# A change to a kernel

A Trainium2 kernel in raw Bass. Each change is traced through the code before it is run; then its result is given, and at the end why.

## The inputs

The reference program's inputs, by name, type and shape:

~~~text
x: float32 [1, 512, 512]
ctx_1024: float32 [1, 8192, 512]
itok_BxS_0_4095: int32 [1, 512]
itok_BxS2_1_4095: int32 [1, 8192]
L0_xattn_W_q: float32 [512, 512]
L0_xattn_b_q: float32 [512]
L0_xattn_W_kv: float32 [512, 1024]
L0_xattn_b_kv: float32 [1024]
L0_xattn_W_o: float32 [512, 512]
L0_xattn_b_o: float32 [512]
L0_attn_w_qkv: float32 [512, 1536]
L0_attn_w_o: float32 [512, 512]
L0_attn_log_scale: float32 [16]
L0_ffn_router_w: float32 [32, 512]
L0_ffn_router_bias: float32 [32]
L0_ffn_gate_w: float32 [32, 128, 512]
L0_ffn_up_w: float32 [32, 128, 512]
L0_ffn_down_w: float32 [32, 512, 128]
L0_ffn_sgate_w: float32 [512, 512]
L0_ffn_sup_w: float32 [512, 512]
L0_ffn_sdown_w: float32 [512, 512]
~~~

## The kernel

This version passes the check below. Parts that the changes do not touch are left out, as marked.

~~~python
import math
from contextlib import ExitStack
import concourse.bass as bass
from concourse import mybir
F32 = mybir.dt.float32
F32R = mybir.dt.float32r
I32 = mybir.dt.int32
ALU = mybir.AluOpType
ACT = mybir.ActivationFunctionType
AX = mybir.AxisListType.X
T = 512
D = 512
NKEY = 8192
NCH = 16
NE = 36
SCALE = 1.0 / math.sqrt(32.0)
EPS = 1e-5
MAGIC = 12582912.0
INV2PI = 0.15915494309189535
P2A = 6.28125
P2B = 0.0019350051879882812
P2C = 3.019915981956753e-07
HALF_PI = 1.5707963267948966
NEG = -1.0e30
class Engine:
    def __init__(self, e, sem):
        self.e, self.sem, self.n, self.seen = e, sem, 0, {}
    def wait(self, *marks):
        for m in marks:
            if m is None:
                continue
            if isinstance(m, list):
                self.wait(*m)
                continue
            sem, value = m
            if self.seen.get(id(sem), 0) < value:
                self.e.wait_ge(sem, value)
                self.seen[id(sem)] = value
    def sig(self, ins):
        self.n += 1
        ins.then_inc(self.sem, 1)
        return (self.sem, self.n)
    def last(self):
        return (self.sem, self.n) if self.n else None
class Lane:
    def __init__(self, sem):
        self.sem, self.n = sem, 0
    def dma(self, q, out, in_):
        out, in_ = (a.bitcast(F32) if a.dtype == F32R else a for a in (out, in_))
        q.e.dma_start(out, in_).then_inc(self.sem, 16)
        self.n += 16
        return (self.sem, self.n)
def build(nc, A, out):
    top = ExitStack()
    with top:
        def sem(name):
            return top.enter_context(nc.semaphore(name))
        PE = Engine(nc.tensor, sem("pe_done"))
        DV = Engine(nc.vector, sem("dve_done"))
        AC = Engine(nc.scalar, sem("act_done"))
        PL = Engine(nc.gpsimd, sem("pool_done"))
        SP = Engine(nc.sync, sem("sp_done"))
        lanes = []
        def lane(name):
            lanes.append(Lane(sem(name)))
            return lanes[-1]
        def stack():
            st = ExitStack()
            def sb(name, shape, dt=F32):
                return st.enter_context(nc.sbuf_tensor(name, shape, dt))
            return st, sb
        def barrier(but=()):
            marks = [x.last() for x in (PE, DV, AC, PL)] + [(l.sem, l.n) for l in lanes if l.n and l not in but]
            for x in (PE, DV, AC, PL, SP):
                x.wait(marks)
        def split(src, hi, lo, ready, free=None, lo_engine=None):
            AC.wait(ready, free)
            m = AC.sig(nc.scalar.copy(hi, src))
            x = lo_engine or DV
            x.wait(ready, free, m)
            return x.sig(x.e.tensor_tensor(lo, src, hi.bitcast(F32), ALU.subtract))
        def mm3(o, lh, ll, rh, rl, nk, first=True, last=True, between=None):
            for k in range(nk):
                for i, (a_, b_) in enumerate(((lh, rh), (lh, rl), (ll, rh))):
                    ins = nc.tensor.matmul(o, a_(k), b_(k), start=first and k + i == 0,
                                           stop=last and k == nk - 1 and i == 2)
                    if between and k + i < nk + 1:
                        between()
            return ins
        kscr = nc.dram_tensor("kscr", (4, NCH, 2, 128, 512), F32, kind="Internal").ap()
        vscr = nc.dram_tensor("vscr", (4, NCH, 128, 512), F32, kind="Internal").ap()
        cscr = nc.dram_tensor("cscr", (8, 2, 2, 16, 2, 512), F32, kind="Internal").ap()
        qscr = nc.dram_tensor("qscr", (4, 128, 4, 512), F32, kind="Internal").ap()
        wscr = nc.dram_tensor("wscr", (NE, 512), F32, kind="Internal").ap()
        PS = top.enter_context(nc.psum_tensor("PS", [128, 8, 512], F32))
        base, sbp = stack()
        ident = sbp("ident", [128, 128])
        cst = sbp("cst", [128, 48])
        ones = sbp("ones", [128, 32])
        X = sbp("X", [128, 4, 512])
        st6 = sbp("st6", [128, 4, 6])
        mv = sbp("mv", [128, 4, 2])
        rstd = sbp("rstd", [128, 4])
        epst = sbp("epst", [128, 1])
        hpi = sbp("hpi", [128, 1])
        l_c = lane("l_const")
        l_a = lane("l_a")
        l_b = lane("l_b")
        l_w = lane("l_w")
        t_const = l_c.dma(SP, ident[:, :], A["c_ident"])
        t_const = l_c.dma(SP, cst[:, :], A["cst"])
        t_x = l_a.dma(SP, X[:, :, :], A["x"].rearrange("o (t p) d -> p (o t) d", p=128))
        t_ones = DV.sig(nc.vector.memset(ones[:, :], 1.0))
        DV.sig(nc.vector.memset(hpi[:, :], HALF_PI))
        t_eps = DV.sig(nc.vector.memset(epst[:, :], EPS))
        def warm(n, bank):
            for i in range(n):
                nc.tensor.matmul(PS[:, bank, 0:128], ident[:, :], ident[:, :], start=True, stop=True)
        def normalize(src, xn, t, ready):
            DV.wait(ready)
            m = DV.sig(nc.vector.bn_stats(st6[:, t, :], src[:, t, :]))
            DV.wait(m)
            m = DV.sig(nc.vector.bn_aggr(mv[:, t, :], st6[:, t, :]))
            AC.wait(m, t_eps)
            m = AC.sig(nc.scalar.activation(rstd[:, t:t + 1], mv[:, t, 1:2], ACT.Sqrt, bias=epst[:, 0:1]))
            DV.wait(m)
            m = DV.sig(nc.vector.reciprocal(rstd[:, t:t + 1], rstd[:, t:t + 1]))
            DV.wait(m)
            return DV.sig(nc.vector.tensor_scalar(xn[:, t, :], src[:, t, :], mv[:, t, 0:1], rstd[:, t:t + 1],
                                                  ALU.subtract, ALU.mult))
        def transpose_tile(xn, hT, lT, t, ready):
            PE.wait(ready, t_const)
            for c in range(4):
                ins = nc.tensor.transpose(PS[:, 4 + t, c * 128:(c + 1) * 128], xn[:, t, c * 128:(c + 1) * 128], ident[:, :])
            cols = slice(t * 128, (t + 1) * 128)
            return split(PS[:, 4 + t, :].rearrange("p (c n) -> p c n", c=4), hT[:, :, cols], lT[:, :, cols], PE.sig(ins))
        def transpose_split(blk, hT, lT, ready, free=None):
            PE.wait(ready, t_const, free)
            tr = []
            for c in range(4):
                for t in range(4):
                    ins = nc.tensor.transpose(PS[:, c, t * 128:(t + 1) * 128], blk(t, c), ident[:, :])
                tr.append(PE.sig(ins))
            done = []
            for c in range(4):
                done.append(split(PS[:, c, :], hT[:, c, :], lT[:, c, :], tr[c], free))
            return done
        cross, sbc = stack()
        nm = sbc("nm", [128, 16, 4])
        R = [sbc(f"R{i}", [128, 4, 512], F32R) for i in range(4)]
        cs2 = sbc("cs2", [128, 2, 4, 512])
        two, sbt = stack()
        Wh = sbt("Wh", [128, 4, 1024], F32R)
        Wl = sbt("Wl", [128, 4, 1024], F32R)
        khd = [sbt(f"khd{i}", [128, 4, 768], F32R) for i in range(2)]
# ... lines 156 to 164 left out
        def write_parts(q, ln, parts, first=0):
            for i, p_ in enumerate(parts):
                m_ = ln.dma(q, qscr[first + i], p_[:, :, :])
            return m_
        def Qs(p_, ix, cols=slice(0, 512)):
            x_ = (Wh, Wl)[ix // 8]
            o_ = ix % 8 * 512
            return x_[p_, o_ // 1024, o_ % 1024 + cols.start:o_ % 1024 + cols.stop]
# ... lines 173 to 175 left out
        kr = [sbx(f"kr{i}", [128, 4, 512]) for i in range(2)]
# ... lines 177 to 182 left out
        wq, wk, wv, xn, qsw = y[0], vo[0], kr[1], ks, ks
# ... lines 184 to 196 left out
        m = AC.sig(nc.scalar.copy(wqh[:, :, :], wq[:, :, :]))
        PL.wait(t_wq, m)
        t_wqs = PL.sig(nc.gpsimd.tensor_tensor(wql[:, :, :], wq[:, :, :], wqh[:, :, :].bitcast(F32), ALU.subtract))
        PE.wait(t_const)
        warm(22, 7)
        t_n = [normalize(X, xn, t, t_x) for t in range(4)]
        t_q = [transpose_tile(xn, xh, xl, t, t_n[t]) for t in range(4)]
        t_wks = split(wk[:, :, :], Wh[:, :, 0:512], Wl[:, :, 0:512], t_wk)
        t_wvs = split(wv[:, :, :], Wh[:, :, 512:1024], Wl[:, :, 512:1024], t_wv, None, PL)
        DV.wait(tp, t_const)
        m = DV.sig(nc.vector.tensor_copy(ang[:, :], posi))
        DV.wait(m)
# ... lines 209 to 214 left out
        for part in (P2A, P2B, P2C):
# ... lines 216 to 219 left out
        t_ang = m
        l_t = lane("l_table")
        l_y = lane("l_y")
        SP.wait(t_wqs)
        t_y0 = l_y.dma(SP, y[0][:, :, :], A["y"][0].rearrange("p (k n) -> p k n", k=4))
        t_y0s = split(y[0][:, :, :], yh[0][:, :, :], yl[0][:, :, :], t_y0, None, PL)
        PE.wait(t_q, t_wqs)
# ... lines 227 to 233 left out
        def swap(q, ln, dst, src):
            for r in range(0, 128, 32):
                ln.dma(q, dst[r:r + 16, :, :], src[r + 16:r + 32, :, :])
                m_ = ln.dma(q, dst[r + 16:r + 32, :, :], src[r:r + 16, :, :])
            return m_
# ... lines 239 to 262 left out
        def query_parts():
            t_qs = split(qe[:, :, :], qh[:, :, :], ql[:, :, :], t_qrot)
            SP.wait(t_qs)
            return t_qs, write_parts(SP, l_q, (qh, ql))
# ... lines 267 to 274 left out
        bank = [0, ev[2:4]]
        k_use[-1] = t_qp
        slot, events = [0], {}
        def at_slot(n, fn, *a_):
            events.setdefault(n, []).append((fn, a_))
        def tick():
            for fn, a_ in events.pop(slot[0], []):
                fn(*a_)
            slot[0] += 1
        def load_y(c):
            if c < NCH:
                SP.wait(yhm.get(c - 1), ylm.get(c - 1))
                yin[c] = l_y.dma(SP, y[0][:, :, :], A["y"][c].rearrange("p (k n) -> p k n", k=4))
        def load_cs(c):
            if c < NCH:
                SP.wait(ropes_done.get(c - 2))
                for r in range(0, 128, 32):
                    csm[c] = l_cs[c % 2].dma(SP, cs[c % 2][r:r + 32, :, :],
                                             cscr[c // 2, c % 2].rearrange("s f t n -> (s f) t n"))
        def y_high(c, k):
            AC.wait(yin[c], k_use.get(c - 2))
            yhm[c] = AC.sig(nc.scalar.copy(yh[c % 2][:, k, :], y[0][:, k, :]))
        def y_low(c):
            PL.wait(yin[c], k_use.get(c - 2), yhm[c])
            ylm[c] = PL.sig(nc.gpsimd.tensor_tensor(yl[c % 2][:, :, :], y[0][:, :, :], yh[c % 2][:, :, :].bitcast(F32),
                                                    ALU.subtract))
            load_y(c + 1)
# ... lines 302 to 316 left out
        def key_high(c, g):
            x_ = khd[c % 2]
            AC.wait(ropes[c][g], max_last.get(c - 2), kh_out.get(c - 2))
            khm[c, g] = AC.sig(nc.scalar.copy(x_[:, g, 0:512], kr[c % 2][:, g, :]))
            DV.wait(ropes[c][g], max_last.get(c - 2))
            khd_m[c, g] = DV.sig(nc.vector.tensor_tensor(x_[:, g, 512:768], kr[c % 2][:, g, 0:256], kr[c % 2][:, g, 256:512],
                                                         ALU.subtract))
        def key_low(c):
            PL.wait(khm[c, 3], kl_out.get(c - 1))
            kl_m[c] = PL.sig(nc.gpsimd.tensor_tensor(kl[:, :, :], kr[c % 2][:, :, :], kh[c % 2][:, :, :].bitcast(F32),
                                                     ALU.subtract))
            SP.wait(khm[c, 3])
            kh_out[c] = l_ko.dma(SP, kscr[:, c, 0].rearrange("g p n -> p g n"), kh[c % 2][:, :, :])
            SP.wait(kl_m[c])
            kl_out[c] = l_ko.dma(SP, kscr[:, c, 1].rearrange("g p n -> p g n"), kl[:, :, :])
        def score_pairs(c, g, qp, which, left, right):
            for t in range(2):
                qt = 2 * qp + t
                for hd in range(4):
                    rows = slice(32 * hd, 32 * hd + 32)
                    keys = slice(256, 512) if hd // 2 == which else slice(512, 768)
                    o = PS[:, 2 * (left if hd // 2 == which else right) + hd % 2, t * 256:(t + 1) * 256]
                    ins = nc.tensor.matmul(o, qh[rows, g, qt * 128:(qt + 1) * 128], khd[c % 2][rows, g, keys],
                                           start=True, stop=True)
            return PE.sig(ins)
        def relu(i, b, m):
            AC.wait(m)
            return AC.sig(nc.scalar.activation(rel[i][:, :, :, :],
                                               PS[:, 2 * b:2 * b + 2, :].rearrange("p j (t n) -> p j t n", t=2), ACT.Relu))
        def larger(c, g, qp, hp, i, b, *marks):
            DV.wait(*marks)
            for j in range(2):
                for t in range(2):
                    m = DV.sig(nc.vector.tensor_tensor_reduce(
                        out=rel[i][:, j, t, :], in0=PS[:, 2 * b + j, t * 256:(t + 1) * 256], in1=rel[i][:, j, t, :],
                        scale=1.0, scalar=NEG, op0=ALU.add, op1=ALU.max,
                        accum_out=mpart[:, 4 * (2 * hp + j) + g, 2 * qp + t, c:c + 1]))
            return m
        def maxima_1(c, i):
            g, qp = i // 2, i % 2
            r = [(cycle[0] + j) % 3 for j in range(3)]
            PE.wait(t_qsplit, khm[c, g], khd_m[c, g], maxfree[r[0]], maxfree[r[1]])
            m = score_pairs(c, g, qp, 0, r[0], r[1])
            half[c, i] = r, relu(0, r[1], m)
        def maxima_2(c, i):
            g, qp = i // 2, i % 2
            r, t_r = half.pop((c, i))
            cycle[0] += 1
            PE.wait(maxfree[r[2]], t_r)
            max_last[c] = m = score_pairs(c, g, qp, 1, r[1], r[2])
            maxfree[r[2]] = t_l = relu(1, r[2], m)
            maxfree[r[1]] = larger(c, g, qp, 1, 0, r[1], m, t_r)
            maxfree[r[0]] = larger(c, g, qp, 0, 1, r[0], t_l)
# ... lines 370 to 375 left out
        NB = 4 * NCH
        kin, vin, qk_use, pv_use = {}, {}, {}, {}
        def load_k(n):
            if n >= NB:
                return
            g, c = n // NCH, n % NCH
            i = n % 3
            SP.wait(pv_use.get(n - 3), qk_use.get(n - 3))
            for row, part in ((0, 0), (32, 0), (64, 1)):
                kin[n] = l_k[i].dma(SP, kp[i][row:row + 32, :, :], kscr[g, c, part].rearrange("(h p) n -> p h n", h=4))
            vin[n] = l_v[i].dma(SP, vt[i], vscr[g, c].rearrange("p (j n) -> p j n", j=4))
        yin[1], yhm[0], ylm[0] = t_y1, t_y0s, t_y0s
        SP.wait(t_cscr)
        load_cs(0)
        load_cs(1)
        PE.wait(ev, t_wks, t_wvs)
        AC.wait(t_wks, t_wvs)
        def at(u, m, fn, *a_):
            at_slot(12 * u + m, fn, *a_)
        for c in range(NCH):
# ... lines 396 to 406 left out
        for c in range(NCH):
            kev[c] = []
            for u in range(8):
# ... lines 410 to 412 left out
                H, L = yh[c % 2], yl[c % 2]
# ... lines 414 to 425 left out
                if u < 4:
                    AC.wait(kl_m.get(c - 2))
                    m = AC.sig(nc.scalar.activation(kr[c % 2][:, u, :], PS[:, 6 + b, :], ACT.Identity,
                                                    bias=cst[:, 12 + u:13 + u]))
                    kev[c].append(m)
                else:
                    AC.wait(v_out.get(c - 1))
                    m = AC.sig(nc.scalar.copy(vo[0][:, :, (u - 4) * 128:(u - 3) * 128],
                                              PS[:, 6 + b, :].rearrange("p (g n) -> p g n", g=4)))
# ... lines 435 to 443 left out
        for i, w_ in enumerate((0, 1, 0)):
# ... lines 445 to 449 left out
        load_k(1)
        PL.wait(max_last[NCH - 2], kl_out[NCH - 1])
        for i in range(2):
            PL.sig(nc.gpsimd.memset(kp[i][96:97, :, :].bitcast(F32), 1.0))
# ... lines 454 to 460 left out
        P = [sb2(f"P{i}", [128, 4, 512]) for i in range(4)]
        acc = [[sb2(f"acc{g}{i}", [128, 4, 512]) for i in range(2)] for g in range(2)]
        rec = sb2("rec", [128, 512])
        on = [sb2(f"on{i}", [128, 512]) for i in range(2)]
# ... lines 465 to 467 left out
        ex = sb2("ex", [128, 4])
        for qt in range(4):
# ... lines 470 to 476 left out
        for j, x_ in enumerate((Wh, Wl)):
# ... lines 478 to 482 left out
        def pool(ins):
            m_ = PL.sig(ins)
            PL.wait(m_)
            return m_
# ... lines 487 to 498 left out
        Pfree, expm, accm = {}, {}, {}
        O, DEN = PS[:, 6, :], PS[:, 7, :]
        dfree = None
        total = NB * 4
        PE.wait(t_qst, t_qmx, t_k1, t_ones)
        accfree = [None, None]
        final = {}
        def on_pe(kt):
            return kt % 8 == 7
        def denominators(g):
            PE.wait(accm[64 * g + 62], accm[64 * g + 61])
            for i in range(2):
                for hd in range(4):
                    ins = nc.tensor.matmul(PS[32 * hd:32 * hd + 32, 7, :], ones[:, :], acc[g % 2][i][:, hd, :],
                                           start=False, stop=i == 1)
            accfree[g % 2] = final[g] = PE.sig(ins)
        def outputs(g):
            DV.wait(final[g])
            m_ = DV.sig(nc.vector.reciprocal(rec[:, :], DEN))
            DV.wait(m_, onm[g])
            free = m_
            o = on[g % 2]
            m_ = DV.sig(nc.vector.tensor_tensor(o[:, :], o[:, :], rec[:, :], ALU.mult))
            DV.wait(m_)
            m_ = DV.sig(nc.vector.tensor_scalar(o[:, :], o[:, :], cst[:, 16 + g:17 + g], None, ALU.add))
            DV.wait(m_)
            m_ = DV.sig(nc.vector.tensor_copy(R[0][:, g, :], o[:, :]))
            DV.wait(m_)
            return free, DV.sig(nc.vector.tensor_tensor(R[1][:, g, :], o[:, :], R[0][:, g, :].bitcast(F32), ALU.subtract))
        onm = {}
        def scores(p):
            s, pr = p // 2, p % 2
            n, j = s // 4, s % 4
            g = s // 64
            b = p % 3
            PE.wait(kin[n], spfree[b])
            for i in range(2):
                hd = 2 * pr + i
                ins = nc.tensor.matmul(PS[:, 2 * b + i, :], kp[n % 3][0:97, hd, j * 128:(j + 1) * 128],
                                       Qs(slice(0, 97), 4 * hd + g), start=True, stop=True)
            m = PE.sig(ins)
            if j == 3:
                qk_use[n] = m
            AC.wait(m, Pfree.get(s - 4), accm.get(s - 4))
            expm[s, pr] = spfree[b] = AC.sig(nc.scalar.activation(
                P[s % 4][:, 2 * pr:2 * pr + 2, :], PS[:, 2 * b:2 * b + 2, :], ACT.Exp, scale=SCALE))
        def add_up(s):
# ... lines 546 to 550 left out
            before = [q for q in range(s - 1, s - 5, -1) if q >= 0 and not on_pe(q)][1] if nth >= 2 else None
            DV.wait(expm[s, 0], expm[s, 1])
            if nth < 2:
                DV.wait(accfree[g % 2], t_wos if g == 1 else None)
                accm[s] = DV.sig(nc.vector.tensor_copy(a[:, :, :], P[s % 4][:, :, :]))
            else:
                DV.wait(accm[before])
                accm[s] = DV.sig(nc.vector.tensor_tensor(a[:, :, :], a[:, :, :], P[s % 4][:, :, :], ALU.add))
        def values(z):
            n, j = z // 4, z % 4
            g, kt = z // 64, z % 64
            PE.wait(vin[n], expm[z, 0], expm[z, 1])
            if kt == 0:
                PE.wait(onm.get(g - 1))
            for hd in range(4):
                ins = nc.tensor.matmul(PS[32 * hd:32 * hd + 32, 6, :], vt[n % 3][:, j, 32 * hd:32 * hd + 32],
                                       P[z % 4][:, hd, :], start=kt == 0, stop=kt == 63)
            if kt == 63:
                m = PE.sig(ins)
                AC.wait(m)
                onm[g] = AC.sig(nc.scalar.copy(on[g % 2][:, :], O))
            if on_pe(kt):
                if kt == 7:
                    PE.wait(dfree)
                for hd in range(4):
                    ins = nc.tensor.matmul(PS[32 * hd:32 * hd + 32, 7, :], ones[:, :], P[z % 4][:, hd, :],
                                           start=kt == 7, stop=False)
            Pfree[z] = pv_use[n] = PE.sig(ins)
            if j == 3:
                load_k(n + 3)
        load_k(2)
        queue, turn = [], 0
# ... lines 583 to 600 left out
        for z in queue:
            values(z)
        denominators(3)
        dfree, t_ot = outputs(3)
        PE.wait(expm[total - 1, 0], expm[total - 1, 1])
        warm(26, 0)
        barrier()
        s2.close()
        two.close()
        me, sbe = stack()
        W = [sbe(f"We{i}", [128, 1536]) for i in range(3)]
# ... lines 612 to 616 left out
        sq, sbq = stack()
        V2 = sbq("V2", [128, 4, 512])
        QK = [[sbq(f"QK{i}{w_}", [128, 4, 512], F32R) for w_ in "hl"] for i in range(2)]
        def project(extra, xn, hT, lT, between=None):
            if extra is not None:
                for qt in range(4):
                    m_ = DV.sig(nc.vector.tensor_tensor(X[:, qt, :], X[:, qt, :], extra, ALU.add))
                DV.wait(m_)
            norm, done = [], []
            for qt in range(6):
                if qt < 4:
                    PE_m = PE.sig(mm3(PS[:, qt, :], lambda k: R[0][:, k, qt * 128:(qt + 1) * 128],
                                      lambda k: R[1][:, k, qt * 128:(qt + 1) * 128],
                                      lambda k: R[2][:, k, :], lambda k: R[3][:, k, :], 4))
                    DV.wait(PE_m)
                    m_ = DV.sig(nc.vector.tensor_tensor(X[:, qt, :], X[:, qt, :], PS[:, qt, :], ALU.add))
                    norm.append(normalize(X, xn, qt, m_))
                if qt >= 4:
                    warm(6, 7)
                if qt >= 2:
                    done.append(transpose_tile(xn, hT, lT, qt - 2, norm[qt - 2]))
            return done, PE_m
        sz, sbw = stack()
        bo = W[0][:, 0:512]
        xn2 = sbw("xn2", [128, 4, 512])
        qk = [sbw(f"qk{i}", [128, 4, 512]) for i in range(2)]
        w3 = [qk[0], qk[1], V2]
        xsw = [xn2, sbw("xsw", [128, 4, 512])]
        idr = sbw("idr", [128, 128], F32R)
        onr = sbw("onr", [128, 128], F32R)
# ... lines 647 to 649 left out
        mxz = [sbw(f"mxz{i}", [128, 4, 128]) for i in range(2)]
        nmz = [sbw(f"nmz{i}", [128, 512], F32R) for i in range(2)]
        sw, sbv = stack()
        w3h = [sbv(f"w3h{i}", [128, 4, 512], F32R) for i in range(2)] + [R[2]]
        w3l = [sbv(f"w3l{i}", [128, 4, 512], F32R) for i in range(2)] + [R[3]]
        t = l_c.dma(SP, bo, A["b_o"].to_broadcast([128, 512]))
        DV.wait(t)
        t_mask = l_m.dma(SP, mask, A["c_mask"])
        l_w3 = [lane(f"l_w3{i}") for i in range(3)]
        t_w3 = [l_w3[p_].dma(SP, w3[p_][:, :, :], A["w_qkv"].rearrange("(k p) n -> p k n", p=128)[:, :, p_ * 512:(p_ + 1) * 512])
                for p_ in range(3)]
        AC.wait(t_ang2)
        m = AC.sig(nc.scalar.activation(cs2[:, 0, :, :], cs2[:, 1, :, :], ACT.Abs))
        AC.wait(m, t_eps)
        AC.sig(nc.scalar.activation(cs2[:, 1, :, :], cs2[:, 1, :, :], ACT.Sin))
        t_sin = AC.sig(nc.scalar.activation(cs2[:, 0, :, :], cs2[:, 0, :, :], ACT.Sin, scale=-1.0, bias=hpi[:, 0:1]))
        def split_w3(p_, free=None):
            return split(w3[p_][:, :, :], w3h[p_][:, :, :], w3l[p_][:, :, :], t_w3[p_], free, PL)
        t_ws = [split_w3(0)]
        t_xT, t_used = project(bo, xn2, R[0], R[1])
        t_ws += [split_w3(1), split_w3(2, t_used)]
        DV.wait(t_sin)
        t_cs2 = DV.sig(nc.vector.tensor_scalar(cs2[:, 1, :, :], cs2[:, 1, :, :], cst[:, 20:21], None, ALU.mult))
        for i in range(2):
            t_mxz = PL.sig(nc.gpsimd.memset(mxz[i][:, :, :], 0.0))
        AC.wait(t_const)
        AC.sig(nc.scalar.copy(idr[:, :], ident[:, :]))
        AC.sig(nc.scalar.activation(onr[:, :], ident[:, :], ACT.Identity, scale=0.0, bias=1.0))
# ... lines 678 to 681 left out
        def rotate(part, g):
            x, y_ = qk[part][:, g, :], xsw[part][:, g, :]
            DV.wait(evs[part][g], t_cs2, t_xT)
            a_ = DV.sig(nc.vector.stream_shuffle(y_, x, halves))
            DV.wait(a_)
            a_ = DV.sig(nc.vector.tensor_tensor(x, x, cs2[:, 0, g, :], ALU.mult))
            b_ = DV.sig(nc.vector.tensor_tensor(y_, y_, cs2[:, 1, g, :], ALU.mult))
            DV.wait(a_, b_)
            rot[part, g] = DV.sig(nc.vector.tensor_tensor(x, x, y_, ALU.add))
        def parts(part, g):
            AC.wait(rot[part, g])
            hi[part, g] = AC.sig(nc.scalar.copy(QK[part][0][:, g, :], qk[part][:, g, :]))
        def low_part(part, g):
            DV.wait(hi[part, g], rot[part, g])
            hl2[part, g] = DV.sig(nc.vector.tensor_tensor(QK[part][1][:, g, :], qk[part][:, g, :],
                                                          QK[part][0][:, g, :].bitcast(F32), ALU.subtract))
        rows = [slice(32 * hd, 32 * hd + 32) for hd in range(4)]
        mred, t_nmt, t_nmz, st_use = {}, {}, {}, {}
        pairfree = [None] * 4
        turn = [0]
        def row_maxima(g, qt, hp, b):
            w = 128 * (qt + 1)
            PE.wait(hi[0, g], hi[1, g], pairfree[b], t_mkr)
            for hd in (2 * hp, 2 * hp + 1):
                nc.tensor.matmul(PS[:, 2 * b + hd % 2, 0:w], QK[0][0][rows[hd], g, qt * 128:(qt + 1) * 128],
                                 QK[1][0][rows[hd], g, 0:w], start=True, stop=False)
            for hd in (2 * hp, 2 * hp + 1):
                ins = nc.tensor.matmul(PS[:, 2 * b + hd % 2, w - 128:w], idr[:, :], mkr[:, 0:128], start=False, stop=True)
            DV.wait(PE.sig(ins), t_nmt.get(g - 2), t_mxz)
            pairfree[b] = mred[g] = DV.sig(nc.vector.tensor_reduce(
                mxz[g % 2][:, qt, 64 * hp:64 * hp + 64:32], PS[:, 2 * b:2 * b + 2, 0:w], AX, ALU.max, negate=True))
        early = [(g, qt, hp) for g in range(2) for qt in (3, 2, 1, 0) for hp in range(2)]
        def between_values():
            if slots[0] >= 18 and slots[0] % 3 == 2 and early:
                row_maxima(*early.pop(0), turn[0] % 2)
                turn[0] += 1
            slots[0] += 1
        slots = [0]
        for part in range(3):
            PE.wait(t_ws[part], t_xT)
            evs[part] = []
            for u in range(4):
# ... lines 724 to 731 left out
                              lambda k: R[0][:, k, :], lambda k: R[1][:, k, :], 4)
                else:
                    ins = mm3(o, lambda k: R[0][:, k, u * 128:(u + 1) * 128], lambda k: R[1][:, k, u * 128:(u + 1) * 128],
                              lambda k: w3h[2][:, k, :], lambda k: w3l[2][:, k, :], 4, between=between_values)
                AC.wait(PE.sig(ins), t_ws[part])
                if part == 0:
                    ins = nc.scalar.mul(qk[0][:, u, :], o, SCALE)
# ... lines 739 to 743 left out
                    if u:
                        parts(part, u - 1)
                        low_part(part, u - 1)
                if part == 2:
                    between_values()
            if part < 2:
                parts(part, 3)
                low_part(part, 3)
        t_v = evs[2]
# ... lines 753 to 756 left out
        t_rw = l_r.dma(SP, rb[:, :], A["router_b"].to_broadcast([128, 32]))
        SP.wait(t_mkr, t_v)
        for e in range(3):
            l_e[e].dma(SP, W[e][:, :], A["w_e"][e])
# ... lines 761 to 763 left out
        rc = [sb4(f"rc{i}", [128, 512]) for i in range(2)]
        oc = [sb4(f"oc{i}", [128, 512]) for i in range(2)]
        pairfree[2], pairfree[3] = evs[2][1], evs[2][3]
        def shifts(g):
            b = 2
            PE.wait(mred[g], pairfree[b])
            for qt in range(4):
                ins = nc.tensor.transpose(PS[:, 2 * b, qt * 128:(qt + 1) * 128], mxz[g % 2][:, qt, :], ident[:, :])
            t_nmt[g] = PE.sig(ins)
            AC.wait(t_nmt[g], st_use.get(g - 2))
            pairfree[b] = t_nmz[g] = AC.sig(nc.scalar.copy(nmz[g % 2][:, :], PS[:, 2 * b, :]))
        pfree, ex2, bursts = {}, {}, []
        def scores(g, j):
            n = len(bursts)
            bursts.append((g, j))
            w = 512 - 128 * j
            bs = (0, 1)
            PE.wait(t_nmz[g], hl2[0, g], hl2[1, g], pairfree[0], pairfree[1])
            o = [PS[:, 2 * bs[hd // 2] + hd % 2, 0:w] for hd in range(4)]
            for i, (kp_, qp_) in enumerate(((0, 0), (1, 0), (0, 1))):
                for hd in range(4):
                    nc.tensor.matmul(o[hd], QK[1][kp_][rows[hd], g, j * 128:(j + 1) * 128],
                                     QK[0][qp_][rows[hd], g, 128 * j:512], start=i == 0, stop=False)
            for hd in range(4):
                nc.tensor.matmul(o[hd], onr[rows[hd], :], nmz[g % 2][rows[hd], 128 * j:512], start=False, stop=False)
            for hd in range(4):
                ins = nc.tensor.matmul(o[hd][:, 0:128], idr[:, :], mkr[:, 128:256], start=False, stop=True)
                if hd % 2:
                    st_use[g] = m = PE.sig(ins)
                    b = bs[hd // 2]
                    AC.wait(m, pfree.get(n - 3))
                    pairfree[b] = ex2[n] = AC.sig(nc.scalar.activation(
                        Pt[n % 3][:, hd - 1:hd + 1, 0:w], PS[:, 2 * b:2 * b + 2, 0:w], ACT.Exp))
        t_at, oc_free, t_wos = {}, {}, []
        def values(n):
            g, j = bursts[n]
            w = 512 - 128 * j
            PE.wait(ex2[n], oc_free.get(g - 1), pairfree[3])
            for hd in range(4):
                nc.tensor.matmul(PS[rows[hd], 6, 128 * j:512], V2[:, j, 128 * g + 32 * hd:128 * g + 32 * hd + 32],
                                 Pt[n % 3][:, hd, 0:w], start=j == 0, stop=j == 3)
            for hd in range(4):
                ins = nc.tensor.matmul(PS[rows[hd], 7, 128 * j:512], ones[:, :], Pt[n % 3][:, hd, 0:w],
                                       start=j == 0, stop=j == 3)
            pfree[n] = m = PE.sig(ins)
            if j == 3:
                AC.wait(m, t_at.get(g - 2))
                c_ = AC.sig(nc.scalar.copy(oc[g % 2][:, :], PS[:, 6, :]))
                DV.wait(m)
                r_ = DV.sig(nc.vector.reciprocal(rc[g % 2][:, :], PS[:, 7, :]))
                oc_free[g] = [c_, r_]
                DV.wait(c_, r_)
                m = DV.sig(nc.vector.tensor_tensor(oc[g % 2][:, :], oc[g % 2][:, :], rc[g % 2][:, :], ALU.mult))
                t_at[g] = split(oc[g % 2][:, :], R[0][:, g, :], R[1][:, g, :], m)
        for i, x_ in enumerate(early):
            row_maxima(*x_, i % 4 if i < len(early) - 4 else i % 3)
        shifts(0)
        late = {g: [(g + 2, qt, hp) for qt in (0, 1, 2, 3) for hp in range(2)] for g in range(2)}
        for g in range(4):
            for j in range(4):
                scores(g, j)
                n = len(bursts) - 1
                if j == 1 and g < 3:
                    shifts(g + 1)
                if g < 2:
                    row_maxima(*late[g][2 * j], 2)
                if n:
                    values(n - 1)
                if g < 2:
                    row_maxima(*late[g][2 * j + 1], 2)
                if g == 2:
                    t_wos.append(split(qk[0][:, j, :], R[2][:, j, :], R[3][:, j, :], t_wo, t_v, PL))
            if g == 2:
                t_rws = split(rw[:, :, :], rwh[:, :, :], rwl[:, :, :], t_rw)
        values(15)
        PE.wait(list(t_at.values()), t_wos)
        t_xT, _ = project(None, xn2, R[0], R[1])
        barrier(l_e)
        s4.close()
        sz.close()
# ... lines 844 to 862 left out
        def load_e(e):
            if e >= NE:
                return
            SP.wait(es.get(e - 3))
            win[e] = l_e[e % 3].dma(SP, W[e % 3][:, :], A["w_e"][e])
        def load_wb(e):
            if e >= NE:
                return
            SP.wait(hm.get(e - 3))
            wbin[e] = l_wb[e % 3].dma(SP, wb[e % 3][:, :], wscr[e:e + 1, :].to_broadcast([128, 512]))
        def split_e(e):
            if e < NE:
                es[e] = split(W[e % 3][:, :], Eh[e % 4][:, :], El[e % 4][:, :], win[e], dn.get(e - 4), PL)
        for e in range(3):
            win[e] = (l_e[e].sem, l_e[e].n)
        t_wT0 = PL.sig(nc.gpsimd.memset(wT[:, :], 1.0))
        PE.wait(t_rws, t_xT)
        m = PE.sig(mm3(PS[0:32, 0, :], lambda k: rwh[:, k, :], lambda k: rwl[:, k, :],
                       lambda k: xh3[:, k, :], lambda k: xl3[:, k, :], 4))
# ... lines 882 to 924 left out
        def weights_out():
            PE.wait(t_rp)
            for t in range(4):
                ins = nc.tensor.transpose(PS[0:32, 0, t * 128:(t + 1) * 128], rp[:, t, :], ident[:, :])
            m = PE.sig(ins)
            AC.wait(m, t_wT0)
            m = AC.sig(nc.scalar.copy(wT[0:32, :], PS[0:32, 0, :]))
            SP.wait(m)
            t_ws = l_c.dma(SP, wscr, wT[:, :])
            return t_ws
        PE.wait(t_xT)
        def weigh(e):
            x = hf_[e % 2][:, :]
            DV.wait(um[e], wbin[e])
            m_ = DV.sig(nc.vector.tensor_tensor(x, x, wb[e % 3][:, :], ALU.mult))
            hm[e] = split(x, hh[e % 2][:, :], hl_[e % 2][:, :], m_, dn.get(e - 2))
        for e in range(NE + 2):
            if e < NE:
                if e >= 1:
                    split_e(e + 1)
                H, L = Eh[e % 4], El[e % 4]
# ... lines 946 to 958 left out
                G, U = PS[:, 4 + 2 * (e % 2), :], PS[:, 5 + 2 * (e % 2), :]
# ... lines 960 to 967 left out
            if e >= 2:
                z = e - 2
                PE.wait(hm[z])
                H, L = Eh[z % 4][:, 1024:1536], El[z % 4][:, 1024:1536]
# ... lines 972 to 982 left out
        SP.wait([(l.sem, l.n) for l in lanes if l.n])
# ... lines 984 to 987 left out
INV_FREQ = None
def kernel(**inputs):
# ... lines 990 to 993 left out
    I = {k: np.asarray(v) for k, v in inputs.items()}
# ... lines 995 to 1007 left out
    cols = np.concatenate([perm, 512 + perm, 1024 + np.arange(512)])
# ... lines 1009 to 1016 left out
    cst = np.zeros((128, 48), f)
# ... lines 1018 to 1043 left out
    feed, A = {}, {}
    for name, a in ar.items():
        a = np.ascontiguousarray(a)
        feed["in_" + name] = a
        A[name] = nc.dram_tensor("in_" + name, a.shape, _mybir.dt.from_np(a.dtype), kind="ExternalInput").ap()
    out = nc.dram_tensor("out_0", (1, 512, 512), _mybir.dt.float32, kind="ExternalOutput").ap()
# ... lines 1050 to 1053 left out
~~~

## The check

Each version is built for the chip and then run in the instruction-level simulator with its race detector on. The run must end, and the outputs must be finite and agree with the reference within bounds. A version can fail by a data race, a semaphore race, a deadlock, NaN or inf, wrong values, a read of memory that it has not written, or a refusal by the build. The simulator fills memory that was never written with NaN and refuses most reads of bytes that still belong to an earlier tile.

## Change 1, to the kernel above

~~~diff
--- before.py
+++ after.py
@@ -103,6 +103,7 @@
         rstd = sbp("rstd", [128, 4])
         epst = sbp("epst", [128, 1])
         hpi = sbp("hpi", [128, 1])
+        zero = sbp("zero", [128, 1])
         l_c = lane("l_const")
         l_a = lane("l_a")
         l_b = lane("l_b")
@@ -111,6 +112,7 @@
         t_const = l_c.dma(SP, cst[:, :], A["cst"])
         t_x = l_a.dma(SP, X[:, :, :], A["x"].rearrange("o (t p) d -> p (o t) d", p=128))
         t_ones = DV.sig(nc.vector.memset(ones[:, :], 1.0))
+        DV.sig(nc.vector.memset(zero[:, :], 0.0))
         DV.sig(nc.vector.memset(hpi[:, :], HALF_PI))
         t_eps = DV.sig(nc.vector.memset(epst[:, :], EPS))
         def warm(n, bank):
@@ -149,6 +151,8 @@
         nm = sbc("nm", [128, 16, 4])
         R = [sbc(f"R{i}", [128, 4, 512], F32R) for i in range(4)]
         cs2 = sbc("cs2", [128, 2, 4, 512])
+        w3q = sbc("w3q", [128, 4, 512])
+        l_w3 = [lane(f"l_w3{i}") for i in range(3)]
         two, sbt = stack()
         Wh = sbt("Wh", [128, 4, 1024], F32R)
         Wl = sbt("Wl", [128, 4, 1024], F32R)
@@ -200,6 +204,8 @@
         PE.wait(t_const)
         warm(22, 7)
         t_n = [normalize(X, xn, t, t_x) for t in range(4)]
+        t_bo = lane("l_bo").dma(SP, kr[0][:, 0, :], A["b_o"].to_broadcast([128, 512]))
+        w_qkv = A["w_qkv"].rearrange("(k p) n -> p k n", p=128)
         t_q = [transpose_tile(xn, xh, xl, t, t_n[t]) for t in range(4)]
         t_wks = split(wk[:, :, :], Wh[:, :, 0:512], Wl[:, :, 0:512], t_wk)
         t_wvs = split(wv[:, :, :], Wh[:, :, 512:1024], Wl[:, :, 512:1024], t_wv, None, PL)
@@ -220,6 +226,9 @@
         t_ang = m
         l_t = lane("l_table")
         l_y = lane("l_y")
+        PL.wait(t_bo, t_n)
+        for t in range(4):
+            t_xb = PL.sig(nc.gpsimd.tensor_tensor(X[:, t, :], X[:, t, :], kr[0][:, 0, :], ALU.add))
         SP.wait(t_wqs)
         t_y0 = l_y.dma(SP, y[0][:, :, :], A["y"][0].rearrange("p (k n) -> p k n", k=4))
         t_y0s = split(y[0][:, :, :], yh[0][:, :, :], yl[0][:, :, :], t_y0, None, PL)
@@ -388,8 +397,9 @@
         SP.wait(t_cscr)
         load_cs(0)
         load_cs(1)
+        t_w3 = [l_w3[0].dma(SP, w3q[:, :, :], w_qkv[:, :, 0:512])]
         PE.wait(ev, t_wks, t_wvs)
-        AC.wait(t_wks, t_wvs)
+        AC.wait(t_wks, t_wvs, t_xb)
         def at(u, m, fn, *a_):
             at_slot(12 * u + m, fn, *a_)
         for c in range(NCH):
@@ -601,9 +611,64 @@
         for z in queue:
             values(z)
         denominators(3)
-        dfree, t_ot = outputs(3)
-        PE.wait(expm[total - 1, 0], expm[total - 1, 1])
-        warm(26, 0)
+        def out_product(qt, k, start, stop):
+            cols = slice(qt * 128, (qt + 1) * 128)
+            for i, (a_, w_) in enumerate(((R[0], R[2]), (R[0], R[3]), (R[1], R[2]))):
+                ins = nc.tensor.matmul(PS[:, qt, :], a_[:, k, cols], w_[:, k, :], start=start and i == 0, stop=stop and i == 2)
+            return ins
+        def out_first(ready, free):
+            PE.wait(free)
+            for k in range(3):
+                PE.wait(ready[k])
+                for qt in range(4):
+                    out_product(qt, k, k == 0, False)
+        def out_last(o, rc_, den, bias, ready):
+            pm = []
+            for qt in range(4):
+                cols = slice(qt * 128, (qt + 1) * 128)
+                DV.wait(ready)
+                m_ = DV.sig(nc.vector.reciprocal(rc_[:, cols], den[:, cols]))
+                DV.wait(m_)
+                m_ = DV.sig(nc.vector.tensor_tensor(o[:, cols], o[:, cols], rc_[:, cols], ALU.mult))
+                AC.wait(m_)
+                hi_ = AC.sig(nc.scalar.activation(R[0][:, 3, cols], o[:, cols], ACT.Identity, bias=bias))
+                DV.wait(m_, hi_)
+                m_ = DV.sig(nc.vector.scalar_tensor_tensor(R[1][:, 3, cols], o[:, cols], bias, R[0][:, 3, cols].bitcast(F32),
+                                                           ALU.add, ALU.subtract))
+                PE.wait(m_, hi_)
+                pm.append(PE.sig(out_product(qt, 3, False, True)))
+            return pm
+        def add_and_measure(pm):
+            for qt in range(4):
+                DV.wait(pm[qt])
+                m_ = DV.sig(nc.vector.tensor_tensor(X[:, qt, :], X[:, qt, :], PS[:, qt, :], ALU.add))
+                DV.wait(m_)
+                m_ = DV.sig(nc.vector.bn_stats(st6[:, qt, :], X[:, qt, :]))
+                DV.wait(m_)
+                m_ = DV.sig(nc.vector.bn_aggr(mv[:, qt, :], st6[:, qt, :]))
+            AC.wait(m_)
+            m_ = AC.sig(nc.scalar.activation(rstd[:, :], mv[:, :, 1], ACT.Sqrt, bias=epst[:, 0:1]))
+            DV.wait(m_)
+            return DV.sig(nc.vector.reciprocal(rstd[:, :], rstd[:, :]))
+        def normalized(xn, hT, lT, ready):
+            tr, done = [], []
+            for qt in range(4):
+                DV.wait(ready)
+                m_ = DV.sig(nc.vector.tensor_scalar(xn[:, qt, :], X[:, qt, :], mv[:, qt, 0:1], rstd[:, qt:qt + 1],
+                                                    ALU.subtract, ALU.mult))
+                PE.wait(m_, t_const)
+                for c in range(4):
+                    ins = nc.tensor.transpose(PS[:, 4 + qt, c * 128:(c + 1) * 128], xn[:, qt, c * 128:(c + 1) * 128], ident[:, :])
+                tr.append(PE.sig(ins))
+            for qt in range(4):
+                cols = slice(qt * 128, (qt + 1) * 128)
+                done.append(split(PS[:, 4 + qt, :].rearrange("p (c n) -> p c n", c=4), hT[:, :, cols], lT[:, :, cols], tr[qt]))
+            return done
+        out_first([t_wos, t_wos, t_ot], [expm[total - 1, 0], expm[total - 1, 1]])
+        AC.wait(onm[3])
+        AC.sig(nc.scalar.activation(ex[:, 0:1], epst[:, 0:1], ACT.Sqrt))
+        pm = out_last(on[1], rec, DEN, cst[:, 19:20], [final[3], onm[3]])
+        t_rstd = add_and_measure(pm)
         barrier()
         s2.close()
         two.close()
@@ -617,30 +682,10 @@
         sq, sbq = stack()
         V2 = sbq("V2", [128, 4, 512])
         QK = [[sbq(f"QK{i}{w_}", [128, 4, 512], F32R) for w_ in "hl"] for i in range(2)]
-        def project(extra, xn, hT, lT, between=None):
-            if extra is not None:
-                for qt in range(4):
-                    m_ = DV.sig(nc.vector.tensor_tensor(X[:, qt, :], X[:, qt, :], extra, ALU.add))
-                DV.wait(m_)
-            norm, done = [], []
-            for qt in range(6):
-                if qt < 4:
-                    PE_m = PE.sig(mm3(PS[:, qt, :], lambda k: R[0][:, k, qt * 128:(qt + 1) * 128],
-                                      lambda k: R[1][:, k, qt * 128:(qt + 1) * 128],
-                                      lambda k: R[2][:, k, :], lambda k: R[3][:, k, :], 4))
-                    DV.wait(PE_m)
-                    m_ = DV.sig(nc.vector.tensor_tensor(X[:, qt, :], X[:, qt, :], PS[:, qt, :], ALU.add))
-                    norm.append(normalize(X, xn, qt, m_))
-                if qt >= 4:
-                    warm(6, 7)
-                if qt >= 2:
-                    done.append(transpose_tile(xn, hT, lT, qt - 2, norm[qt - 2]))
-            return done, PE_m
         sz, sbw = stack()
-        bo = W[0][:, 0:512]
         xn2 = sbw("xn2", [128, 4, 512])
         qk = [sbw(f"qk{i}", [128, 4, 512]) for i in range(2)]
-        w3 = [qk[0], qk[1], V2]
+        w3 = [w3q, qk[1], V2]
         xsw = [xn2, sbw("xsw", [128, 4, 512])]
         idr = sbw("idr", [128, 128], F32R)
         onr = sbw("onr", [128, 128], F32R)
@@ -652,26 +697,28 @@
         sw, sbv = stack()
         w3h = [sbv(f"w3h{i}", [128, 4, 512], F32R) for i in range(2)] + [R[2]]
         w3l = [sbv(f"w3l{i}", [128, 4, 512], F32R) for i in range(2)] + [R[3]]
-        t = l_c.dma(SP, bo, A["b_o"].to_broadcast([128, 512]))
-        DV.wait(t)
         t_mask = l_m.dma(SP, mask, A["c_mask"])
-        l_w3 = [lane(f"l_w3{i}") for i in range(3)]
-        t_w3 = [l_w3[p_].dma(SP, w3[p_][:, :, :], A["w_qkv"].rearrange("(k p) n -> p k n", p=128)[:, :, p_ * 512:(p_ + 1) * 512])
-                for p_ in range(3)]
+        t_w3 += [l_w3[p_].dma(SP, w3[p_][:, :, :], w_qkv[:, :, p_ * 512:(p_ + 1) * 512]) for p_ in (1, 2)]
+        def w3_high(p_):
+            AC.wait(t_w3[p_])
+            return AC.sig(nc.scalar.copy(w3h[p_][:, :, :], w3[p_][:, :, :]))
+        def w3_low(p_, m_):
+            DV.wait(t_w3[p_], m_)
+            return DV.sig(nc.vector.tensor_tensor(w3l[p_][:, :, :], w3[p_][:, :, :], w3h[p_][:, :, :].bitcast(F32), ALU.subtract))
+        for i in range(2):
+            t_mxz = PL.sig(nc.gpsimd.memset(mxz[i][:, :, :], 0.0))
+        w3m = [w3_high(0)]
+        t_xT = normalized(xn2, R[0], R[1], t_rstd)
+        t_ws = [w3_low(0, w3m[0])]
         AC.wait(t_ang2)
         m = AC.sig(nc.scalar.activation(cs2[:, 0, :, :], cs2[:, 1, :, :], ACT.Abs))
         AC.wait(m, t_eps)
         AC.sig(nc.scalar.activation(cs2[:, 1, :, :], cs2[:, 1, :, :], ACT.Sin))
         t_sin = AC.sig(nc.scalar.activation(cs2[:, 0, :, :], cs2[:, 0, :, :], ACT.Sin, scale=-1.0, bias=hpi[:, 0:1]))
-        def split_w3(p_, free=None):
-            return split(w3[p_][:, :, :], w3h[p_][:, :, :], w3l[p_][:, :, :], t_w3[p_], free, PL)
-        t_ws = [split_w3(0)]
-        t_xT, t_used = project(bo, xn2, R[0], R[1])
-        t_ws += [split_w3(1), split_w3(2, t_used)]
+        w3m += [w3_high(1), w3_high(2)]
         DV.wait(t_sin)
         t_cs2 = DV.sig(nc.vector.tensor_scalar(cs2[:, 1, :, :], cs2[:, 1, :, :], cst[:, 20:21], None, ALU.mult))
-        for i in range(2):
-            t_mxz = PL.sig(nc.gpsimd.memset(mxz[i][:, :, :], 0.0))
+        t_ws += [w3_low(1, w3m[1]), w3_low(2, w3m[2])]
         AC.wait(t_const)
         AC.sig(nc.scalar.copy(idr[:, :], ident[:, :]))
         AC.sig(nc.scalar.activation(onr[:, :], ident[:, :], ACT.Identity, scale=0.0, bias=1.0))
@@ -698,7 +745,6 @@
         rows = [slice(32 * hd, 32 * hd + 32) for hd in range(4)]
         mred, t_nmt, t_nmz, st_use = {}, {}, {}, {}
         pairfree = [None] * 4
-        turn = [0]
         def row_maxima(g, qt, hp, b):
             w = 128 * (qt + 1)
             PE.wait(hi[0, g], hi[1, g], pairfree[b], t_mkr)
@@ -710,13 +756,6 @@
             DV.wait(PE.sig(ins), t_nmt.get(g - 2), t_mxz)
             pairfree[b] = mred[g] = DV.sig(nc.vector.tensor_reduce(
                 mxz[g % 2][:, qt, 64 * hp:64 * hp + 64:32], PS[:, 2 * b:2 * b + 2, 0:w], AX, ALU.max, negate=True))
-        early = [(g, qt, hp) for g in range(2) for qt in (3, 2, 1, 0) for hp in range(2)]
-        def between_values():
-            if slots[0] >= 18 and slots[0] % 3 == 2 and early:
-                row_maxima(*early.pop(0), turn[0] % 2)
-                turn[0] += 1
-            slots[0] += 1
-        slots = [0]
         for part in range(3):
             PE.wait(t_ws[part], t_xT)
             evs[part] = []
@@ -732,7 +771,7 @@
                               lambda k: R[0][:, k, :], lambda k: R[1][:, k, :], 4)
                 else:
                     ins = mm3(o, lambda k: R[0][:, k, u * 128:(u + 1) * 128], lambda k: R[1][:, k, u * 128:(u + 1) * 128],
-                              lambda k: w3h[2][:, k, :], lambda k: w3l[2][:, k, :], 4, between=between_values)
+                              lambda k: w3h[2][:, k, :], lambda k: w3l[2][:, k, :], 4)
                 AC.wait(PE.sig(ins), t_ws[part])
                 if part == 0:
                     ins = nc.scalar.mul(qk[0][:, u, :], o, SCALE)
@@ -744,8 +783,6 @@
                     if u:
                         parts(part, u - 1)
                         low_part(part, u - 1)
-                if part == 2:
-                    between_values()
             if part < 2:
                 parts(part, 3)
                 low_part(part, 3)
@@ -764,6 +801,8 @@
         rc = [sb4(f"rc{i}", [128, 512]) for i in range(2)]
         oc = [sb4(f"oc{i}", [128, 512]) for i in range(2)]
         pairfree[2], pairfree[3] = evs[2][1], evs[2][3]
+        AC.wait(t_v)
+        AC.sig(nc.scalar.activation(rstd[:, 0:1], epst[:, 0:1], ACT.Exp))
         def shifts(g):
             b = 2
             PE.wait(mred[g], pairfree[b])
@@ -794,7 +833,7 @@
                     AC.wait(m, pfree.get(n - 3))
                     pairfree[b] = ex2[n] = AC.sig(nc.scalar.activation(
                         Pt[n % 3][:, hd - 1:hd + 1, 0:w], PS[:, 2 * b:2 * b + 2, 0:w], ACT.Exp))
-        t_at, oc_free, t_wos = {}, {}, []
+        t_at, oc_free, t_wos, last_o = {}, {}, [], []
         def values(n):
             g, j = bursts[n]
             w = 512 - 128 * j
@@ -806,7 +845,11 @@
                 ins = nc.tensor.matmul(PS[rows[hd], 7, 128 * j:512], ones[:, :], Pt[n % 3][:, hd, 0:w],
                                        start=j == 0, stop=j == 3)
             pfree[n] = m = PE.sig(ins)
-            if j == 3:
+            if j == 3 and g == 3:
+                AC.wait(m, t_at.get(g - 2))
+                c_ = AC.sig(nc.scalar.copy(oc[1][:, :], PS[:, 6, :]))
+                last_o.extend([m, c_])
+            elif j == 3:
                 AC.wait(m, t_at.get(g - 2))
                 c_ = AC.sig(nc.scalar.copy(oc[g % 2][:, :], PS[:, 6, :]))
                 DV.wait(m)
@@ -815,29 +858,34 @@
                 DV.wait(c_, r_)
                 m = DV.sig(nc.vector.tensor_tensor(oc[g % 2][:, :], oc[g % 2][:, :], rc[g % 2][:, :], ALU.mult))
                 t_at[g] = split(oc[g % 2][:, :], R[0][:, g, :], R[1][:, g, :], m)
-        for i, x_ in enumerate(early):
-            row_maxima(*x_, i % 4 if i < len(early) - 4 else i % 3)
+        for i, (qt, hp) in enumerate((qt, hp) for qt in (3, 2, 1, 0) for hp in range(2)):
+            row_maxima(0, qt, hp, i % 3)
+            warm(4, 7)
         shifts(0)
-        late = {g: [(g + 2, qt, hp) for qt in (0, 1, 2, 3) for hp in range(2)] for g in range(2)}
+        rest = {g: [(g + 1, qt, hp) for qt in (3, 2, 1, 0) for hp in range(2)] for g in range(3)}
         for g in range(4):
             for j in range(4):
                 scores(g, j)
                 n = len(bursts) - 1
-                if j == 1 and g < 3:
-                    shifts(g + 1)
-                if g < 2:
-                    row_maxima(*late[g][2 * j], 2)
+                if g < 3:
+                    row_maxima(*rest[g][2 * j], 2)
                 if n:
                     values(n - 1)
-                if g < 2:
-                    row_maxima(*late[g][2 * j + 1], 2)
-                if g == 2:
+                if g < 3:
+                    row_maxima(*rest[g][2 * j + 1], 2)
+                    if j == 3:
+                        shifts(g + 1)
+                if g == 1:
                     t_wos.append(split(qk[0][:, j, :], R[2][:, j, :], R[3][:, j, :], t_wo, t_v, PL))
             if g == 2:
                 t_rws = split(rw[:, :, :], rwh[:, :, :], rwl[:, :, :], t_rw)
         values(15)
-        PE.wait(list(t_at.values()), t_wos)
-        t_xT, _ = project(None, xn2, R[0], R[1])
+        AC.sig(nc.scalar.activation(rstd[:, 0:1], epst[:, 0:1], ACT.Sqrt))
+        out_first([[t_wos, t_at[0]], t_at[1], t_at[2]], [pairfree[0], pairfree[1]])
+        pm = out_last(oc[1], rc[1], PS[:, 7, :], zero[:, 0:1], last_o)
+        t_rstd = add_and_measure(pm)
+        warm(8, 6)
+        t_xT = normalized(xn2, R[0], R[1], t_rstd)
         barrier(l_e)
         s4.close()
         sz.close()
~~~

### Trace

1. Hunks, in order.
 - Base: `zero` [128,1], with a DVE memset.
 - `cross`: `w3q` [128,4,512] (8 KiB a partition); the three `l_w3` lanes move here.
 - Setup: `b_o` is loaded into `kr[0][:, 0, :]` on a new lane; GpSimd adds it into X (`t_xb`).
 - Key phase: `w3q` is loaded on `l_w3[0]`; AC also waits `t_xb`.
 - End of phase 2: `out_first`, `out_last`, `add_and_measure`, `normalized` replace `outputs(3)`, `warm(26, 0)` and `project`. Banks 0-3 hold products, 4-7 transposes.
 - Third phase: `w3[0]` is `w3q`; the low parts move from GpSimd to DVE; the mxz memsets come earlier.
 - `early`, `between_values` and `turn` go.
 - `AC.wait(t_v)` and a dummy Exp into `rstd[:, 0:1]` are added.
 - `values` defers the last group to `last_o`; the row maxima are reordered, with `warm(4, 7)` between them.
 - The tail uses the new helpers and `warm(8, 6)`.

2. Space. `w3q` adds 8192 bytes in all three phases. For the third: base about 9.2 KB, cross 57.6 KB, W 18.4 KB, V2 and QK 41.0 KB, sz about 43 KB, sw 32.8 KB, about 202 KB against roughly 213 KB (208 KiB), without the omitted allocations after W. The first phase depends on omitted allocations too. The totals cannot be formed, so a small build risk remains.

3. X and `kr[0]`. Does the add hit X while `normalize` reads it? `PL.wait(t_bo, t_n)` lists the last DVE reader of all four tiles. The first printed writer of `kr[0][:, 0, :]` is the AC activation at c=0, u=0; `AC.wait(t_wks, t_wvs, t_xb)` precedes it. `wv` is `kr[1]`, another buffer. Whether omitted rotary lines use `kr[0]` is not visible.

4. `w3q`. Its load is awaited through `t_w3[0]` in `w3_high(0)` and `w3_low(0, ...)`. List indices 0, 1, 2 match after `t_w3 +=`. `qk[1]` and V2 still receive theirs after the barrier, and their overwriting evacuations follow `AC.wait(..., t_ws[part])`.

5. First `out_first`: k=0 waits only `t_wos`, yet reads `R[0][:, 0, :]` and `R[1][:, 0, :]`, written by `outputs(0)`. Is anything missing? `denominators(3)` has already waited `accm[254]` on the DVE counter. Completions on that strict FIFO engine are counted in order, and `outputs(0)` was issued many DVE instructions earlier. k=2 waits `t_ot`, the latest printed name for an `outputs` result. Banks 0-3 are free through `expm[255,0]` and `expm[255,1]`, the last AC exps. These reads are ordered.

6. `out_last`, qt=0: DVE waits `final[3]` and `onm[3]`, takes the reciprocal of bank 7, and multiplies after a wait. AC writes the high part after `m_`; DVE forms `(o + bias) - high` after both; PE waits both. All operands start at partition 0. The matmuls use start False in bank 0, whose group k=0, i=0 opened. At qt=3 the same holds in bank 3. Each bank has only one group, so no start clears another's bits.

7. `add_and_measure`: DVE reads bank qt after `pm[qt]`. Each X, st6 and mv dependency has a wait. The Sqrt takes `mv[:, :, 1]`, four values, into `rstd[:, :]`, four values; its wait on the last `bn_aggr` covers the earlier three by count. In `normalized`, tile 0 writes `xn2`, PE transposes into bank 4, tile 3 into bank 7. The barrier separates the first call from phase 2. The shapes agree.

8. The `rstd` dummy Exp comes after `AC.wait(t_v)`. The DVE readers of `rstd` preceded the transposes, and AC waited PE for those in `split`. It hits no live value.

9. `warm(4, 7)`. It writes `PS[:, 7, 0:128]` on PE with no wait of its own. Who last read bank 7? The line `pairfree[2], pairfree[3] = evs[2][1], evs[2][3]` says that part 2, the V projection, evacuates pair 2 (banks 4, 5) by u=1 and pair 3 (banks 6, 7) by u=3. The old `early` maxima used pairs 0 and 1 during part 2, which agrees with V occupying banks 4-7. The line choosing `o` is omitted, but this record puts u=3 in bank 7. Its evacuation waits `PE.sig(ins)`, so it begins only after the last V matmul.

10. Which waits has PE made before the first `warm(4, 7)`? At i=0, `row_maxima(0, 3, 0, 0)` executes `PE.wait(hi[0, g], hi[1, g], pairfree[b], t_mkr)`. `hi[0,0]` and `hi[1,0]` are AC marks from parts 0 and 1, smaller than `evs[2][3]`. `pairfree[0]` is `evs[1][1]`, also smaller than `evs[2][3]`. `t_mkr` comes from mask preparation ahead of the projections. Then `warm(4, 7)` is issued. i=1 has `pairfree[1]` at `evs[1][3]`; i=2 brings `evs[2][1]`, still short of `evs[2][3]`. i=3 uses a DVE reduce mark that does not depend on `evs[2][3]` either.

11. Could another new line order it? `AC.wait(t_v)` holds AC, and `SP.wait(t_mkr, t_v)` holds SP; neither holds PE. The printed waits on `pairfree[3]` stand in `values(n)`, after all eight warm bursts. The DVE wait inside `row_maxima` is for its own matmul, which PE does not need before warming. So PE may overwrite columns 0-127 of bank 7 while AC reads V tile 3 from it. The Trainium skill's PSUM page says that TensorE writing and ScalarE reading one bank and quadrant at once raises an error, and reads return wrong data. Omitted lines just after `t_v = evs[2]` could hold a PE wait, but none is printed.

12. Remaining maxima. `rest[g]` writes `mxz[(g+1) % 2]` after `t_nmt[g-1]`. `shifts(g+1)` follows all eight, and the DVE count of `mred` covers them. Bank pair 2 is handed on through `pairfree[2]`. These close.

13. Tail. `t_wos` at g=1 overwrites R[2] and R[3] after `t_v`. `out_first` waits `t_at[0..2]`, `t_wos`, `pairfree[0]` and `pairfree[1]`. `last_o` carries the AC copy of bank 6 and the PE mark for bank 7. `warm(8, 6)` follows PE waits on `hi_`, an AC mark later than that copy. Transposes into bank 7 wait DVE marks later than its reciprocals. Unlike the burst in step 9, this one is guarded.

14. Weighing. The fault met first on the printed lines is the unguarded PE write of bank 7 against the V evacuation, an unordered access on every schedule if u=3 sits in bank 7. The doubts are the omitted bank line, possible omitted waits, and the space total. The forecast is a data race in PSUM.

Verdict before the run: it fails with a data race (chance of passing: 24 in 100).

### Result

The version failed with a data race.

~~~text
PsumBankConflict: PSUM bank conflict (core 0): Activation READ(PS) and the earlier PE WRITE(PS) both use PSUM bank 7, partitions 0-31, and nothing orders them: the earlier instruction is PE instruction #6124 and engine Activation is only synchronized with PE instructions through #6108.
Prior Instruction I-13964 :  PE Matmult out=[dt.float32@PS_set+3584:[[4096, 128], [1, 128]]] in=[dt.float32@ident_set:[[128, 128], [1, 128]], dt.float32@ident_set:[[128, 128], [1, 128]]] start_tensor_calc=True stop_tensor_calc=True tile_size=(128, 128) tile_position=(0, 0) 
Current Instruction I-13924 : ACT TensorCopy wait:S[pe_done]>=1189 out=[dt.float32@V2_set+1536:[[2048, 128], [1, 512]]] in=[dt.float32@PS_set+3584:[[4096, 128], [1, 512]]]  update:S[act_done]++1
~~~

## Trying a fix

Step 10 found this fault: PE instruction #6124 is a `warm(4, 7)` matmul, and the Activation read of bank 7 into `V2_set+1536` is V tile 3. PE needs `evs[2][3]` before the first burst; one wait on `t_v` ahead of the loop covers all eight.

~~~diff
--- before.py
+++ after.py
@@ -859,4 +859,5 @@
                 m = DV.sig(nc.vector.tensor_tensor(oc[g % 2][:, :], oc[g % 2][:, :], rc[g % 2][:, :], ALU.mult))
                 t_at[g] = split(oc[g % 2][:, :], R[0][:, g, :], R[1][:, g, :], m)
+        PE.wait(t_v)
         for i, (qt, hp) in enumerate((qt, hp) for qt in (3, 2, 1, 0) for hp in range(2)):
             row_maxima(0, qt, hp, i % 3)
~~~

`PE.wait(t_v)` makes PE wait for the Activation marks of all four V evacuations, so every warming write to bank 7 follows the read of tile 3. Those evacuations need only PE work issued earlier, so no deadlock arises. No space or count changes. The tail was not reached by the failing run, so a fault in the reordered maxima or in `out_last` could still show; the printed waits there appear to close. Chance of passing: 86 in 100.

The patched version passed the check.

The run confirms that `PE.wait(t_v)` closes the bank 7 conflict and that no later fault stops the check; the patched version was not run on a chip. It cures the fault. The forecast's "need only PE work issued earlier" is too narrow: `AC.wait(PE.sig(ins), t_ws[part])` also needs the split marks, issued earlier too. It gives up running the first row maxima beside the last V evacuation; a wait between `row_maxima` and the first `warm(4, 7)` would keep that for i=0.

## Why change 1 failed

The deciding rule is that two engines' accesses to one PSUM bank and quadrant must be ordered, as the message and the Trainium skill's PSUM page have it. Before the change no `warm` on bank 7 stood between the V projection and `values`, where PE waits `pairfree[3]`. By that page, overlapping accesses on a chip raise `PSUM_COLLISION` and can corrupt the read; a late copy would also read warm products as V.

The trace in hindsight. The forecast before the run was right, and by the true cause. Steps 9 to 11 decided it. Step 9 inferred bank 7 for the fourth V tile from `pairfree`, because the line choosing `o` is left out; the message confirms it. Step 11's doubt about an omitted PE wait is settled by the message too. Step 2's space doubt is settled for the build, since the program reached the simulator. The patched version passed, and its run reports nothing against the closings in steps 3 to 8, 12 and 13.

To carry over. When filler matmuls with no wait of their own are added, or work that used to precede them is moved, find the last access to the bank they write, read or write, on another engine and name the wait on the TensorE queue that covers it. A wait held by a neighbouring call for a different bank pair serves only if its mark is ordered after that access, as the one before `warm(8, 6)` is; the marks waited for before the first `warm(4, 7)` are not.
